# A change to a kernel

A Trainium2 kernel in Tile for eight cores. Each change is traced through the code before it is run; then its result is given, and at the end why.

## The inputs

From the reference program:

~~~python
kernel_name = 'mk_vit_tower_d1_tok_img1024_r4_0c5a11'
~~~

The reference program's inputs, by name, type and shape, before any split over the cores:

~~~text
x: bfloat16 [16, 3, 96, 96]
L0_tok_weight: bfloat16 [256, 768]
L0_tok_class_token: bfloat16 [1, 1, 256]
L0_tok_pos_embedding: bfloat16 [1, 1, 256]
L0_attn_Wqkv: bfloat16 [256, 768]
L0_attn_Wout: bfloat16 [256, 256]
L0_attn_bout: bfloat16 [256]
L0_ffn_w_q: bfloat16 [256, 512]
L0_ffn_w_k: bfloat16 [256, 512]
L0_ffn_w_gate: bfloat16 [256, 64]
L0_ffn_value_experts: bfloat16 [8, 8, 256, 64]
L0_ffn_output_experts: bfloat16 [8, 8, 64, 256]
~~~

## The kernel

This version passes the check below.

~~~python
import numpy as np
import ml_dtypes
from concourse import bass, mybir
BF = mybir.dt.bfloat16
F32 = mybir.dt.float32
ALU = mybir.AluOpType
ACT = mybir.ActivationFunctionType
AX = mybir.AxisListType
NEG = -1.0e30
MAGIC = 12582912.0
P = 37
T = 74
def input_shard_spec():
    return {"x": (("core_a", "core_b", "hbm"), None, None, None)}
def _consts():
    bf = ml_dtypes.bfloat16
    def pack(items):
        cols, parts, off = {}, [], 0
        for name, a in items:
            full = np.zeros((128, a.shape[1]), np.float32)
            full[: a.shape[0]] = a
            cols[name] = (off, a.shape[0], a.shape[1])
            off += a.shape[1]
            parts.append(full)
        return np.concatenate(parts, 1).astype(bf), cols
    perm = np.zeros((72, 72))
    for b in range(2):
        for c in range(3):
            for h in range(6):
                for s in range(2):
                    perm[b * 36 + c * 12 + h * 2 + s, (c * 2 + s) * 12 + b * 6 + h] = 1
    a_items = [("perm", perm), ("eye6", np.eye(6)), ("ident", np.eye(128))]
    i2 = np.zeros((P, 128))
    i2[:, :P] = np.eye(P)
    i2[:, 64 : 64 + P] = np.eye(P)
    k = np.arange(P)
    onesb = np.zeros((128, 128))
    onesb[:P, :P] = 1
    onesb[64 : 64 + P, 64 : 64 + P] = 1
    i2x = np.zeros((128, P))
    i2x[:P] = np.eye(P)
    i2x[64 : 64 + P] = np.eye(P)
    swp = np.zeros((128, 128))
    for r in range(128):
        swp[r ^ 1, r] = 1
    sel = np.zeros((2, 128, 128))
    for u in range(2):
        for q in range(128):
            sel[u, 2 * (q % 64) + u, q] = 1
    l2 = np.zeros((2, T))
    l2[0] = 1
    l2[1, 0] = 1
    l2[1, P] = 1
    b_items = [
        ("i2", i2),
        ("mkq", np.where(k[:, None] > k[None, :], NEG, 0.0)),
        ("mqk", np.where(k[None, :] > k[:, None], NEG, 0.0)),
        ("onesb", onesb),
        ("i2x", i2x),
        ("swp", swp),
        ("sel0", sel[0]),
        ("sel1", sel[1]),
        ("l2", l2),
        ("rev", np.tile(8.0 - np.arange(8), (128, 1))),
    ]
    ca, acols = pack(a_items)
    i = np.arange(8, dtype=np.float32)
    theta = np.power(np.float32(10000.0), np.float32(-2.0) * (i - np.float32(1.0)) / np.float32(16)).astype(np.float32)
    ang = np.arange(P, dtype=np.float32)[:, None] * theta[None, :]
    cos, sin = np.cos(ang), np.sin(ang)
    r = np.arange(128)
    pair = (r % 16) // 2
    sgn = np.where(r % 2 == 0, -1.0, 1.0)
    ct = np.tile(cos[:, pair].T, (1, 2))
    st = np.tile((sin[:, pair] * sgn[None, :]).T, (1, 2))
    cs = np.where((r % 32 < 16)[:, None], ct, st)
    cb, bcols = pack(b_items + [("ct", ct), ("st", st), ("cs", cs)])
    return ca, acols, cb, bcols
def kernel(tc, ins, outs):
    nc = tc.nc
    ca_np, acols, cb_np, bcols = _consts()
    ca_d = nc.inline_tensor(ca_np, name="ca_const")
    cb_d = nc.inline_tensor(cb_np, name="cb_const")
    x = ins["x"]
    with (
        tc.sbuf_pool(name="sb", bufs=1) as sb,
        tc.psum_pool(name="ps", bufs=1) as pp,
    ):
      with tc.manual_schedule():
        def ps(name, shape, bank, dt=F32):
            return pp.tile(shape, dt, name=name, offset=bank * 2048)
        def st(name, shape, dt=BF):
            return sb.tile(shape, dt, name=name)
        mm = nc.tensor.matmul
        V_ = nc.vector
        S_ = nc.scalar
        G_ = nc.gpsimd
        X = st("X", [72, 768])
        CA = st("CA", list(ca_np.shape))
        W = st("W", [128, 2, 768])
        Wqkv = st("Wqkv", [128, 2, 768])
        R2 = st("R2", [2, 256])
        CB = st("CB", list(cb_np.shape))
        Wo = st("Wo", [128, 4, 256])
        Bo = st("Bo", [1, 256])
        Wg = st("Wg", [128, 2, 64])
        Wq = st("Wq", [128, 2, 512])
        Wk = st("Wk", [128, 2, 512])
        V = st("V", [128, 4, 8, 4, 64])
        V2 = st("V2", [128, 4, 4, 4, 128])
        O = st("O", [128, 32, 256])
        S_.preload_act_table_set("natural_log_exp_and_others")
        dma = nc.sync.dma_start
        tw = ins["L0_tok_weight"].rearrange("(c p) n -> p c n", c=2)
        wor = ins["L0_attn_Wout"].rearrange("(c j r) n -> j r c n", j=4, r=16)
        vr = ins["L0_ffn_value_experts"].rearrange("e h (p c) k -> e p h (c k)", c=4)
        orr = ins["L0_ffn_output_experts"].rearrange("e (g h) k d -> g (h k) e d", h=2)
        Ov = O[:].rearrange("p (g e) d -> p g e d", g=4)
        pc = lambda n: ins[n].rearrange("(p c) n -> p c n", c=2)
        def load_v(e):
            dma(out=V[64 * (e % 2) : 64 * (e % 2) + 64, e // 2].rearrange("p h c k -> p h (c k)"), in_=vr[e])
        def load_wo(j):
            dma(out=Wo[32 * j : 32 * j + 16], in_=wor[j])
        dma(out=X[:], in_=x.rearrange("b c (h s p) w -> (b c h s) (p w)", s=2, p=8))
        S_.dma_start(out=CA[:], in_=ca_d[:, :])
        dma(out=W[:, 0], in_=tw[:, 0])
        S_.dma_start(out=W[:, 1], in_=tw[:, 1])
        wz = st("wz", [128, 512])
        V_.memset(wz[:, 0:256].bitcast(F32), 0.0)
        V_.memset(wz[:, 256:512].bitcast(F32), 0.0)
        onef = st("onef", [128, 128], F32)
        G_.memset(onef[:], 1.0)
        ones = st("ones", [128, 128])
        G_.memset(ones[:], 1.0)
        oneb = st("oneb", [128, 128])
        G_.memset(oneb[:], 1.0 / 256)
        eps6 = st("eps6", [128, 2], F32)
        G_.memset(eps6[:, 0:1], 1e-6)
        G_.memset(eps6[:, 1:2], 1e-5)
        xTs, sqs = [], []
        for i in range(2):
            xT = st(f"xT{i}", [128, 2, 2, 64])
            G_.memset(xT[:, :, :, 36:64].bitcast(F32), 0.0)
            xTs.append(xT)
            sqs.append(st(f"sq{i}", [128, 2, 2, 64]))
        v1 = st("v1", [128, 272])
        G_.memset(v1[:, 256:272], 0.0)
        G_.memset(Wo[:].bitcast(F32), 0.0)
        dma(out=Wqkv[:], in_=pc("L0_attn_Wqkv"))
        dma(out=CB[:], in_=cb_d[:, :])
        dma(out=R2[0:1, :], in_=ins["L0_tok_pos_embedding"][0])
        dma(out=R2[1:2, :], in_=ins["L0_tok_class_token"][0])
        dma(out=Wq[:], in_=pc("L0_ffn_w_q"))
        load_wo(0)
        load_wo(1)
        dma(out=Wk[:], in_=pc("L0_ffn_w_k"))
        load_wo(2)
        load_wo(3)
        load_v(0)
        dma(out=Bo[:], in_=ins["L0_attn_bout"].rearrange("(o n) -> o n", o=1))
        dma(out=Wg[:], in_=pc("L0_ffn_w_gate"))
        for e in range(1, 8):
            load_v(e)
        for g in range(4):
            dma(out=Ov[:, g], in_=orr[g])
        def ca(name, rows=None, hi=None):
            o, r, n = acols[name]
            return CA[0 : (rows or r), o : o + (hi or n)]
        def cb(name, rows=None):
            o, r, n = bcols[name]
            return CB[0 : (rows or r), o : o + n]
        ident = ca("ident")
        warm = ps("warm", [128, 512], 5)
        def fill(n, cols=512):
            for _ in range(n):
                mm(warm[:, 0:cols], lhsT=wz[:, 0:128], rhs=wz[:, 0:cols], start=True, stop=True)
        A = st("A", [72, 6])
        X2 = st("X2", [72, 6, 128])
        Xw = X[:].rearrange("r (p w q) -> r w p q", p=8, w=6)
        X2w = X2[:].rearrange("r w (p q) -> r w p q", p=8)
        V_.tensor_reduce(out=A[:], in_=Xw, axis=AX.XY, op=ALU.max, apply_absolute_value=True)
        S_.copy(out=X2w[:, 0:4], in_=Xw[:, 0:4])
        G_.tensor_copy(out=X2w[:, 4:6], in_=Xw[:, 4:6])
        idp = st("idp", [64, 64, 2])
        G_.tensor_copy(out=idp[:], in_=ca("ident", rows=64, hi=64).unsqueeze(2).broadcast_to([64, 64, 2]))
        psA = ps("psA", [6, 72], 3, BF)
        psX = ps("psX", [128, 6, 72], 2, BF)
        psU = ps("psU", [128, 1], 6)
        psW = [ps("psW0", [128, 3, 256], 0, BF), ps("psW1", [128, 3, 256], 1, BF)]
        psB = ps("psB", [128, 2, 6, 12], 4)
        WA = st("WA", [128, 2, 768])
        U16 = mybir.dt.uint16
        def wabs(c):
            V_.tensor_scalar(out=WA[:, c].bitcast(U16), in0=W[:, c].bitcast(U16), scalar1=0x7FFF, scalar2=None, op0=ALU.bitwise_and)
        def wsum(c):
            for g in range(6):
                mm(psU[:], lhsT=WA[:, c, g * 128 : g * 128 + 128], rhs=ones[:, 0:1], start=(c == 0 and g == 0), stop=(c == 1 and g == 5))
        def wtrans(c, gs):
            for g in gs:
                ch, s = g // 2, g % 2
                src = W[:, c, s * 384 : (s + 1) * 384].rearrange("o (n t) -> o t n", t=3)[:, ch]
                nc.tensor.transpose(out=psW[g // 3][:, g % 3, c * 128 : (c + 1) * 128], in_=src, identity=ident)
        fill(6)
        fill(1, 256)
        nc.tensor.transpose(out=psA[:], in_=A[:], identity=ca("perm"))
        for w in range(6):
            nc.tensor.transpose(out=psX[:, w], in_=X2[:, w], identity=ca("perm"))
        wabs(0)
        wtrans(0, range(6))
        M = st("M", [6, 12])
        V_.tensor_reduce(out=M[:], in_=psA[:].rearrange("w (g n) -> w n g", g=6), axis=AX.X, op=ALU.max)
        XS = st("XS", [128, 6, 72])
        S_.copy(out=XS[:], in_=psX[:])
        XTs = st("XTs", [128, 6, 72])
        Ms = st("Ms", [6, 2, 12], F32)
        V_.tensor_scalar(out=Ms[:, 1], in0=M[:], scalar1=1e-8, scalar2=1.0 / 127.0, op0=ALU.max, op1=ALU.mult)
        wabs(1)
        V_.reciprocal(out=Ms[:, 0], in_=Ms[:, 1])
        D = st("D", [6, 2, 6, 12], F32)
        def dexp(u, eng):
            eng.tensor_tensor(
                out=D[:, u], in0=Ms[:, u].unsqueeze(1).broadcast_to([6, 6, 12]),
                in1=ca("eye6").unsqueeze(2).broadcast_to([6, 6, 12]), op=ALU.mult,
            )
        def bcast(u):
            mm(psB[:, u].rearrange("p w n -> p (w n)"), lhsT=onef[0:6, :], rhs=D[:, u].rearrange("r w n -> r (w n)"), start=True, stop=True)
        dexp(0, V_)
        dexp(1, G_)
        V_.tensor_tensor(out=XTs[:], in0=XS[:], in1=XS[:], op=ALU.mult)
        wsum(0)
        wsum(1)
        bcast(0)
        asum = st("asum", [128, 1], F32)
        V_.tensor_copy(out=asum[:], in_=psU[:])
        MS = ps("MS", [128, 512], 2)
        psS, psM2 = MS[:, 128:129], MS[:, 0:72]
        wtrans(1, range(3))
        mm(psS, lhsT=onef[:], rhs=asum[:], start=True, stop=True)
        wtrans(1, range(3, 6))
        for g in range(6):
            mm(psM2.rearrange("p (w n) -> p w n", w=6), lhsT=ones[:], rhs=XTs[:].rearrange("p w (g n) -> p g w n", g=6)[:, g], start=(g == 0), stop=(g == 5))
        r0 = st("r0", [128, 72], F32)
        S_.activation(out=r0[:], in_=psM2, func=ACT.Ln, scale=1.0 / 768.0, bias=eps6[:, 0:1])
        S_.activation(out=r0[:], in_=r0[:], func=ACT.Exp, scale=-0.5)
        th = st("th", [128, 3], F32)
        nw = 1.0 / (256 * 768)
        U32 = mybir.dt.uint32
        Y = st("Y", [128, 6, 72], F32)
        V_.tensor_tensor(
            out=Y[:].rearrange("p g (n w) -> p w g n", w=6),
            in0=XS[:].rearrange("p w (g n) -> p w g n", g=6),
            in1=psB[:, 0].unsqueeze(2).broadcast_to([128, 6, 6, 12]),
            op=ALU.mult,
        )
        V_.tensor_scalar(out=th[:, 0:1], in0=psS, scalar1=0.5 * nw, scalar2=0.5e-5, op0=ALU.mult, op1=ALU.max)
        V_.tensor_scalar(out=th[:, 1:2], in0=psS, scalar1=-0.5 * nw, scalar2=-0.5e-5, op0=ALU.mult, op1=ALU.min)
        V_.tensor_scalar(out=th[:, 2:3], in0=psS, scalar1=0.5 * nw, scalar2=0.5e-5, op0=ALU.mult, op1=ALU.max)
        V_.tensor_scalar(out=th[:, 0:2].bitcast(U32), in0=th[:, 0:2].bitcast(U32), scalar1=1, scalar2=None, op0=ALU.bitwise_or)
        V_.tensor_scalar(out=Y[:], in0=Y[:], scalar1=MAGIC, scalar2=MAGIC - 128.0, op0=ALU.add, op1=ALU.max)
        XTq = st("XTq", [128, 6, 72])
        V_.tensor_scalar(out=XTq[:], in0=Y[:], scalar1=MAGIC + 127.0, scalar2=MAGIC, op0=ALU.min, op1=ALU.subtract)
        WT = st("WT", [128, 3, 256])
        G1 = st("G1", [128, 6, 256])
        G2 = st("G2", [128, 6, 256])
        S_.copy(out=WT[:], in_=psW[0][:])
        S_.activation(out=G1[:, 3:5], in_=psW[1][:, 0:2], func=ACT.Sign, bias=th[:, 1:2])
        S_.activation(out=G2[:, 3:5], in_=psW[1][:, 0:2], func=ACT.Sign, bias=th[:, 0:1])
        fill(4)
        bcast(1)
        psC = ps("psC", [128, 2, T], 3)
        for c in range(2):
            mm(psC[:, c], lhsT=R2[:].rearrange("r (o c) -> r c o", c=2)[:, c], rhs=cb("l2"), start=True, stop=True)
        hb = st("hb", [128, 2, T])
        h1 = st("h1", [128, 2, T], F32)
        psP = ps("psP", [128, 2, 512], 6)
        def tproj(G, gs, first=False, last=False):
            for g in gs:
                for c in range(2):
                    mm(psP[:, c, 0:72], lhsT=G[:, g].rearrange("p (o c) -> p c o", c=2)[:, c], rhs=XTq[:, g],
                       start=(first and g == gs[0]), stop=(last and g == gs[-1]))
        fill(2)
        V_.tensor_scalar(out=G1[:, 0:3], in0=WT[:], scalar1=th[:, 0:1], scalar2=2.0, op0=ALU.is_gt, op1=ALU.mult)
        V_.tensor_scalar(out=G2[:, 0:3], in0=WT[:], scalar1=th[:, 1:2], scalar2=-2.0, op0=ALU.is_lt, op1=ALU.mult)
        V_.tensor_scalar(out=G1[:, 5], in0=psW[1][:, 2], scalar1=th[:, 0:1], scalar2=2.0, op0=ALU.is_gt, op1=ALU.mult)
        V_.tensor_scalar(out=G2[:, 5], in0=psW[1][:, 2], scalar1=th[:, 1:2], scalar2=-2.0, op0=ALU.is_lt, op1=ALU.mult)
        tproj(G1, (0, 1, 2), first=True)
        tproj(G1, (3, 4))
        tproj(G2, (0, 1, 2))
        tproj(G1, (5,))
        tproj(G2, (3, 4))
        tproj(G2, (5,), last=True)
        S_.copy(out=h1[:], in_=psC[:])
        S_.copy(out=hb[:], in_=psC[:])
        dq = st("dq", [128, 72], F32)
        V_.scalar_tensor_tensor(
            out=dq[:].rearrange("p (n w) -> p w n", w=6), in0=psB[:, 1], scalar=th[:, 2:3],
            in1=r0[:].rearrange("p (w n) -> p w n", w=6), op0=ALU.mult, op1=ALU.mult,
        )
        fill(2)
        tp = st("tp", [128, 2, 72], F32)
        V_.tensor_tensor(out=tp[:], in0=psP[:, :, 0:72], in1=dq[:].unsqueeze(1).broadcast_to([128, 2, 72]), op=ALU.mult)
        pv = lambda t: t[:].rearrange("p c (b t) -> p c b t", b=2)[:, :, :, 1:P]
        tpv = tp[:].rearrange("p c (b t) -> p c b t", b=2)
        V_.tensor_tensor(out=pv(hb), in0=tpv, in1=pv(h1), op=ALU.add)
        WX = [st(f"WX{i}", [128, 2, 4, 4, 32]) for i in range(2)]
        def pad(dst, half, src_off, swap):
            d = dst[:].rearrange("p c m j (f r) -> p c f (m j) r", f=2)[:, :, half]
            w = Wqkv[:, :, src_off : src_off + 256].rearrange("p c (h r) -> p c h r", h=16)
            if not swap:
                G_.tensor_copy(out=d, in_=w)
            else:
                d = d.rearrange("p c h (i t) -> p c t h i", t=2)
                w = w.rearrange("p c h (i t) -> p c t h i", t=2)
                for c in range(2):
                    for t in range(2):
                        G_.tensor_copy(out=d[:, c, t], in_=w[:, c, 1 - t])
        pad(WX[1], 0, 256, False)
        pad(WX[1], 1, 256, False)
        pad(WX[0], 0, 0, False)
        pad(WX[0], 1, 0, True)
        Z = st("Z", [64, 64, 64])
        G_.tensor_copy(out=Z[:].bitcast(F32), in_=idp[:].bitcast(F32).broadcast_to([64, 64, 32]))
        gv = st("gv", [128, 32, 2, 64])
        G_.memset(gv[:].rearrange("p i b t -> p (i b) t")[:, :, 36:64].bitcast(F32), 0.0)
        for a in range(4):
            for u in range(2):
                G_.tensor_copy(
                    out=V2[:, a].bitcast(F32).rearrange("p c f (u k) -> p c f u k", u=2)[:, :, :, u],
                    in_=V[:, a].bitcast(F32).rearrange("p (c u) f k -> p c u f k", u=2)[:, :, u],
                )
        def ln_center(h, i, bank):
            psm = ps(f"psm{i}", [128, T], bank)
            for c in range(2):
                mm(psm[:], lhsT=oneb[:], rhs=h[:, c], start=(c == 0), stop=(c == 1))
            V_.tensor_tensor(
                out=xTs[i][:, :, :, 0:P], in0=h[:].rearrange("p c (b t) -> p c b t", b=2),
                in1=psm[:].rearrange("p (b t) -> p b t", b=2).unsqueeze(1).broadcast_to([128, 2, 2, P]), op=ALU.subtract,
            )
            V_.tensor_tensor(out=sqs[i][:], in0=xTs[i][:], in1=xTs[i][:], op=ALU.mult)
        def ln_var(i, bank):
            sq = sqs[i]
            psv = ps(f"psvr{i}", [128, T + 1], bank)
            for c in range(2):
                mm(psv[:, 0:T].rearrange("p (b t) -> p b t", b=2), lhsT=oneb[:], rhs=sq[:, c, :, 0:P], start=(c == 0), stop=(c == 1))
            for c in range(2):
                mm(psv[:, T : T + 1], lhsT=sq[:, c].rearrange("p b t -> p (b t)"), rhs=oneb[:, 0:1], start=(c == 0), stop=(c == 1))
            return psv
        def ln_rstd(psv, i):
            rs = st(f"rs{i}", [128, T + 1], F32)
            S_.activation(out=rs[:], in_=psv[:], func=ACT.Ln, bias=eps6[:, 1:2])
            S_.activation(out=rs[:], in_=rs[:], func=ACT.Exp, scale=-0.5)
            return rs
        fill(2)
        ln_center(hb, 0, 0)
        V_.tensor_tensor(out=pv(h1), in0=tpv, in1=pv(h1), op=ALU.add)
        xT = xTs[0]
        xTf = [xT[:, c].rearrange("p b t -> p (b t)") for c in range(2)]
        xTt = [xT[:, c, :, 0:P] for c in range(2)]
        fl = lambda t: t[:].rearrange("p m b t -> p m (b t)")
        psK = ps("psK", [128, 4, T], 2)
        psQ = ps("psQ", [128, 4, T], 3)
        psKs = ps("psKs", [128, 4, T], 4)
        def proj(dst, lhs, rhs):
            for m in range(4):
                for c in range(2):
                    mm(dst[:, m].rearrange("p (b t) -> p b t", b=2), lhsT=lhs(m, c), rhs=rhs[c], start=(c == 0), stop=(c == 1))
        wx = lambda W_: (lambda m, c: W_[:, c, m].rearrange("p j r -> p (j r)"))
        fill(2)
        proj(psK, wx(WX[1]), xTt)
        psvr0 = ln_var(0, 1)
        proj(psQ, wx(WX[0]), xTt)
        qu = st("qu", [128, 4, 2, P])
        ku = st("ku", [128, 4, 2, P])
        qr = st("qr", [128, 4, 2, P])
        kr = st("kr", [128, 4, 2, P])
        m1 = st("m1", [128, 4, 2, P])
        m2 = st("m2", [128, 4, 2, P])
        r25 = st("r25", [128, 1], F32)
        tab = lambda n: cb(n).unsqueeze(1).broadcast_to([128, 4, T])
        S_.copy(out=fl(ku), in_=psK[:])
        rs = ln_rstd(psvr0, 0)
        mm(psKs[:], lhsT=cb("swp"), rhs=fl(ku), start=True, stop=True)
        V_.tensor_tensor(out=fl(m1), in0=fl(ku), in1=tab("ct"), op=ALU.mult)
        V_.tensor_tensor(out=fl(qu), in0=psQ[:], in1=rs[:, 0:T].unsqueeze(1).broadcast_to([128, 4, T]), op=ALU.mult)
        V_.tensor_scalar(out=r25[:], in0=rs[:, T : T + 1], scalar1=0.25, scalar2=None, op0=ALU.mult)
        V_.tensor_tensor(out=fl(m2), in0=psKs[:], in1=tab("st"), op=ALU.mult)
        V_.tensor_tensor(out=kr[:], in0=m1[:], in1=m2[:], op=ALU.add)
        V_.tensor_tensor(out=fl(qr), in0=fl(qu), in1=tab("cs"), op=ALU.mult)
        fill(2)
        psV = ps("psV", [128, 256], 2)
        for c in range(2):
            mm(psV[:], lhsT=xTf[c], rhs=Wqkv[:, c, 512:768], start=(c == 0), stop=(c == 1))
        S_.activation(out=v1[:, 0:256], in_=psV[:], func=ACT.Copy, scale=rs[:, T : T + 1])
        zer = wz[:, 0:148].rearrange("p (m n) -> p m n", m=4)
        mask = cb("mkq", rows=128).unsqueeze(1).broadcast_to([128, 4, P])
        def pair(name, bank):
            t = ps(name, [128, 2, 512], bank)
            return t, [t[:, i, 0:148].rearrange("p (m n) -> p m n", m=4) for i in range(2)]
        def init(tv, rhs):
            for v in tv:
                mm(v, lhsT=cb("i2", rows=128), rhs=rhs, start=True, stop=False, skip_group_check=True)
        def scores(tvs, q, k, K, js):
            for c in range(4):
                for j, tv in zip(js, tvs):
                    for b in range(2):
                        mm(tv[b * 64 : b * 64 + P, c], lhsT=k[32 * j : 32 * j + K, c, b], rhs=q[32 * j : 32 * j + K, c, b],
                           start=False, stop=(c == 3 and b == 1), skip_group_check=True)
        def expo(e, i, t):
            S_.activation(out=e[:, 2 * i : 2 * i + 2].rearrange("p j m n -> p j (m n)"), in_=t[:, :, 0:148], func=ACT.Exp, scale=r25[:])
        eu = st("eu", [128, 4, 4, P])
        er = st("er", [128, 4, 4, P])
        suA, suAv = pair("suA", 6)
        suB, suBv = pair("suB", 0)
        init(suAv, zer)
        init(suBv, zer)
        fill(3)
        scores(suAv + suBv, qu, ku, 16, range(4))
        expo(eu, 0, suA)
        expo(eu, 1, suB)
        srA, srAv = pair("srA", 2)
        init(srAv, mask)
        fill(1)
        scores(srAv, qr, kr, 32, (0, 1))
        expo(er, 0, srA)
        srB, srBv = pair("srB", 6)
        init(srBv, mask)
        scores(srBv, qr, kr, 32, (2, 3))
        expo(er, 1, srB)
        psD = ps("psD", [128, 2, 512], 0)
        for j in range(4):
            for b in range(2):
                r = slice(b * 64, b * 64 + P)
                mm(psD[32 * j : 32 * j + 32, b, 0:148], lhsT=ones[r, 0:32], rhs=eu[r, j].rearrange("p m n -> p (m n)"), start=True, stop=True, skip_group_check=True)
        rd = st("rd", [128, 2, 148], F32)
        S_.activation(out=rd[:], in_=psD[:, :, 0:148], func=ACT.Ln)
        S_.activation(out=rd[:], in_=rd[:], func=ACT.Exp, scale=-1.0)
        psY = ps("psY", [128, 2, 512], 2)
        fill(1)
        for j2 in range(2):
            for c in range(4):
                for j in (2 * j2, 2 * j2 + 1):
                    for b in range(2):
                        r = slice(b * 64, b * 64 + P)
                        hd = 4 * c + j
                        mm(psY[32 * j : 32 * j + 32, b, c * P : c * P + P], lhsT=v1[r, 16 * hd : 16 * hd + 32], rhs=er[r, j, c], start=True, stop=True, skip_group_check=True)
        yT = st("yT", [128, 4, 2, P])
        V_.tensor_tensor(
            out=yT[:].rearrange("p c b t -> p b c t"), in0=psY[:, :, 0:148].rearrange("p b (c t) -> p b c t", c=4),
            in1=rd[:].rearrange("p b (c t) -> p b c t", c=4), op=ALU.mult,
        )
        psO = ps("psO", [128, 2, 512], 6)
        for c in range(2):
            mm(psO[:, c, 0:T], lhsT=Bo[:].rearrange("r (o c) -> r c o", c=2)[:, c], rhs=ones[0:1, 0:T], start=True, stop=False)
        fill(3)
        for c in range(2):
            for m in range(4):
                mm(psO[:, c, 0:T], lhsT=Wo[:, m].rearrange("p (o c) -> p c o", c=2)[:, c], rhs=yT[:, m].rearrange("p b t -> p (b t)"), start=False, stop=(m == 3))
        hb2 = st("hb2", [128, 2, T])
        h2 = st("h2", [128, 2, T], F32)
        V_.tensor_tensor(out=hb2[:], in0=psO[:, :, 0:T], in1=h1[:], op=ALU.add)
        fill(2)
        ln_center(hb2, 1, 0)
        x2 = xTs[1]
        x2f = [x2[:, c].rearrange("p b t -> p (b t)") for c in range(2)]
        x2t = [x2[:, c, :, 0:P] for c in range(2)]
        psG = ps("psG", [128, 8, 8], 1)
        psq = ps("psq", [128, 4, T], 2)
        psk = ps("psk", [128, 4, T], 3)
        psx = ps("psx", [128, 4, T], 5)
        fill(2)
        for c in range(2):
            mm(psG[:], lhsT=x2f[c], rhs=Wg[:, c], start=(c == 0), stop=(c == 1))
        for f in range(4):
            mm(psx[:, f].rearrange("p (b t) -> p b t", b=2), lhsT=cb(f"sel{f // 2}"), rhs=x2t[f % 2], start=True, stop=True)
        psvr1 = ln_var(1, 4)
        proj(psq, lambda m, c: Wq[:, c, m * 128 : (m + 1) * 128], x2t)
        proj(psk, lambda m, c: Wk[:, c, m * 128 : (m + 1) * 128], x2t)
        x4 = st("x4", [128, 4, T])
        S_.copy(out=x4[:], in_=psx[:])
        rs2 = ln_rstd(psvr1, 1)
        ml = st("ml", [128, 8], F32)
        eq = st("eq", [128, 8, 8], F32)
        key = st("key", [128, 8, 8], F32)
        m8 = st("m8", [128, 8], F32)
        ge = st("ge", [128, 8], F32)
        gm = st("gm", [128, 4, 8, 2])
        q2 = st("q2", [128, 4, 2, P])
        k2 = st("k2", [128, 4, 2, P])
        rb = rs2[:, 0:T].unsqueeze(1).broadcast_to([128, 4, T])
        V_.tensor_reduce(out=ml[:], in_=psG[:], axis=AX.X, op=ALU.max)
        V_.tensor_tensor(out=eq[:], in0=psG[:], in1=ml[:].unsqueeze(2).broadcast_to([128, 8, 8]), op=ALU.subtract)
        V_.tensor_tensor(out=h2[:], in0=psO[:, :, 0:T], in1=h1[:], op=ALU.add)
        V_.scalar_tensor_tensor(out=key[:], in0=eq[:], scalar=0.0, in1=cb("rev").unsqueeze(1).broadcast_to([128, 8, 8]), op0=ALU.is_ge, op1=ALU.mult)
        V_.tensor_scalar(out=ge[:], in0=ml[:], scalar1=rs2[:, T : T + 1], scalar2=-1.0, op0=ALU.mult, op1=ALU.mult)
        V_.tensor_reduce(out=m8[:], in_=key[:], axis=AX.X, op=ALU.max)
        S_.activation(out=ge[:], in_=ge[:], func=ACT.Exp)
        V_.tensor_tensor(out=eq[:], in0=key[:], in1=m8[:].unsqueeze(2).broadcast_to([128, 8, 8]), op=ALU.is_equal)
        V_.tensor_scalar(out=ge[:], in0=ge[:], scalar1=1.0, scalar2=None, op0=ALU.add)
        V_.reciprocal(out=ge[:], in_=ge[:])
        V_.tensor_tensor(out=gm[:].rearrange("p c e t -> p c t e"), in0=eq[:].rearrange("p (c t) e -> p c t e", t=2), in1=ge[:].rearrange("p (c t) -> p c t", t=2).unsqueeze(3).broadcast_to([128, 4, 2, 8]), op=ALU.mult)
        V_.tensor_tensor(out=fl(q2), in0=psq[:], in1=rb, op=ALU.mult)
        V_.tensor_tensor(out=fl(k2), in0=psk[:], in1=rb, op=ALU.mult)
        exp_of = lambda i: i // 8 * 8 + 2 * (i % 4) + i // 4 % 2
        vt = st("vt", [128, 32, T])
        gB = st("gB", [128, 32, T])
        vals = st("vals", [128, 4, 128])
        oT = st("oT", [128, 4, 2, P])
        GO = st("GO", [128, 32, T])
        ea = st("ea", [128, 2, 4, P])
        rd2 = st("rd2", [128, 2, 148], F32)
        gT = st("gT", [64, T])
        nm = st("nm", [128, 2, 4])
        DD = st("DD", [128, 2, 4, P])
        def values(c, bank):
            t = ps(f"psvt{c}", [128, 8, 128], bank)
            for a in range(4):
                for f in range(4):
                    for rho in range(2):
                        mm(t[:, 4 * rho + a, 0:T], lhsT=V2[64 * rho : 64 * rho + 64, a, c, f],
                           rhs=x4[64 * rho : 64 * rho + 64, f], start=(f == 0), stop=(f == 3), skip_group_check=True)
            return t
        def vevac(eng, c, t):
            eng(out=vt[:, 8 * c : 8 * c + 8], in_=t[:, :, 0:T])
        def gates(blk):
            t = ps(f"psgb{blk}", [128, 4, 128], (4, 5)[blk % 2])
            i0 = blk * 4
            for i in range(4):
                e = exp_of(i0 + i)
                mm(t[:, i, 0:T], lhsT=Z[:, 2 * e : 2 * e + 2].rearrange("r a k -> r (a k)"), rhs=gT[:], start=True, stop=True)
            S_.copy(out=gB[:, i0 : i0 + 4], in_=t[:, :, 0:T])
        bt = lambda ap: ap.rearrange("p i (b t) -> p i b t", b=2)
        def gated(blk, eng):
            i0 = blk * 4
            eng.tensor_tensor(out=gv[:, i0 : i0 + 4, :, 0:P], in0=bt(vt[:, i0 : i0 + 4]), in1=bt(gB[:, i0 : i0 + 4]), op=ALU.mult)
        def esum(c):
            psE = ps(f"psE{c}", [128, 128], 0)
            for i in range(8):
                mm(psE[:], lhsT=gv[:, 8 * c + i].rearrange("p b t -> p (b t)"), rhs=ident, start=(i == 0), stop=(i == 7))
            S_.activation(out=vals[:, c], in_=psE[:], func=ACT.Copy, scale=rs2[:, T : T + 1])
        def combine(c, eng):
            V_.tensor_tensor(out=oT[:, c], in0=pso[c][:, :, 0:P], in1=rd2[:, :, c * P : c * P + P], op=ALU.mult)
            eng.tensor_tensor(out=GO[:, c * 8 : c * 8 + 8], in0=gB[:, c * 8 : c * 8 + 8], in1=oT[:, c].rearrange("p b t -> p (b t)").unsqueeze(1).broadcast_to([128, 8, T]), op=ALU.mult)
        def project(c):
            for u in range(2):
                for i in range(8 * c, 8 * c + 8):
                    mm(psF[:, u], lhsT=O[:, exp_of(i)].rearrange("p (d c) -> p c d", c=2)[:, u], rhs=GO[:, i], start=(i == 8), stop=(i == 31), skip_group_check=True)
        t0 = values(0, 0)
        vevac(S_.copy, 0, t0)
        t1 = values(1, 6)
        psGT = ps("psGT", [64, 2, 64], 4, BF)
        nc.tensor.transpose(out=psGT[:].rearrange("p b t -> p (b t)"), in_=gm[:].rearrange("p c e t -> p (c e t)"), identity=ident)
        S_.copy(out=gT[:].rearrange("p (b t) -> p b t", b=2), in_=psGT[:, :, 0:P])
        gates(0)
        gates(1)
        gated(0, G_)
        vevac(S_.copy, 1, t1)
        t2 = values(2, 0)
        ss = ps("ss", [128, 2, 512], 2)
        sv = lambda p, o: ss[:, p, o : o + 148].rearrange("p (m n) -> p m n", m=4)
        for o, m, lhs, rhs in ((0, "mqk", q2, k2), (148, "mkq", k2, q2)):
            for p in range(2):
                mm(sv(p, o), lhsT=cb("i2", rows=128), rhs=cb(m, rows=128).unsqueeze(1).broadcast_to([128, 4, P]), start=True, stop=False, skip_group_check=True)
            for c in range(4):
                for p in range(2):
                    for b in range(2):
                        mm(sv(p, o)[b * 64 : b * 64 + P, c], lhsT=lhs[64 * p : 64 * p + 64, c, b], rhs=rhs[64 * p : 64 * p + 64, c, b],
                           start=False, stop=(o == 0 and c == 3 and b == 1), skip_group_check=True)
        gated(1, V_)
        V_.tensor_reduce(out=nm[:], in_=ss[:, :, 0:148].rearrange("p f (m n) -> p f m n", m=4), axis=AX.X, op=ALU.max, negate=True)
        G_.tensor_tensor(
            out=DD[:].rearrange("p f c n -> p (f c) n"), in0=cb("i2x").unsqueeze(1).broadcast_to([128, 8, P]),
            in1=nm[:].rearrange("p f c -> p (f c)").unsqueeze(2).broadcast_to([128, 8, P]), op=ALU.mult,
        )
        gates(2)
        gates(3)
        gated(2, G_)
        gated(3, V_)
        t3 = values(3, 6)
        for p in range(2):
            mm(sv(p, 148), lhsT=cb("onesb"), rhs=DD[:, p], start=False, stop=True, skip_group_check=True)
        S_.activation(out=ea[:].rearrange("p f m n -> p f (m n)"), in_=ss[:, :, 148:296], func=ACT.Exp, scale=0.125)
        vevac(S_.copy, 2, t2)
        vevac(V_.tensor_copy, 3, t3)
        esum(0)
        gates(4)
        gates(5)
        gated(4, V_)
        gated(5, V_)
        psd = ps("psd", [128, 2, 512], 2)
        for p in range(2):
            for b in range(2):
                r = slice(b * 64, b * 64 + P)
                mm(psd[64 * p : 64 * p + 64, b, 0:148], lhsT=ones[r, 0:64], rhs=ea[r, p].rearrange("p m n -> p (m n)"), start=True, stop=True, skip_group_check=True)
        S_.activation(out=rd2[:], in_=psd[:, :, 0:148], func=ACT.Ln)
        S_.activation(out=rd2[:], in_=rd2[:], func=ACT.Exp, scale=-1.0)
        pso = {}
        def attend(c):
            pso[c] = ps(f"pso{c}", [128, 2, 512], (6, 2)[c % 2])
            for p in range(2):
                for b in range(2):
                    r = slice(b * 64, b * 64 + P)
                    mm(pso[c][64 * p : 64 * p + 64, b, 0:P], lhsT=vals[r, c, 64 * p : 64 * p + 64], rhs=ea[r, p, c], start=True, stop=True, skip_group_check=True)
        psF = ps("psF", [128, 2, 512], 4)[:, :, 0:T]
        attend(0)
        esum(1)
        gates(6)
        gates(7)
        combine(0, G_)
        attend(1)
        gated(6, V_)
        gated(7, V_)
        esum(2)
        combine(1, V_)
        attend(2)
        esum(3)
        combine(2, V_)
        project(1)
        attend(3)
        project(2)
        combine(3, V_)
        project(0)
        project(3)
        resT = st("resT", [128, 2, T])
        V_.tensor_tensor(out=resT[:], in0=psF, in1=h2[:], op=ALU.add)
        psR = ps("psR", [T, 2, 128], 6, BF)
        for u in range(2):
            nc.tensor.transpose(out=psR[:, u], in_=resT[:, u], identity=ident)
        res = st("res", [T, 256])
        S_.copy(out=res[:].rearrange("t (d c) -> t c d", c=2), in_=psR[:])
      every = st("every", [T, 8, 256])
      with tc.collective(replica_groups=[list(range(8))], shared_outs=[every[:]], sems=1) as cc:
          (recv,) = cc.sems
          inc = cc.remote_dma_broadcast_einops(every[:], res[:], remote_sem=recv, repeat="R p f -> S p R f")
          cc.wait_inc(recv, inc, acquire=[every[:]])
      ov = outs[0].rearrange("(r b) t d -> (b t) r d", b=2)
      nc.sync.dma_start(out=ov[:, 0:4], in_=every[:, 0:4])
      S_.dma_start(out=ov[:, 4:8], in_=every[:, 4:8])
~~~

## The check

Each version is built for the chip and then run in the instruction-level simulator with its race detector on. The run must end, and the outputs must be finite and agree with the reference within bounds. A version can fail by a data race, a semaphore race, a deadlock, NaN or inf, wrong values, a read of memory that it has not written, or a refusal by the build. The simulator fills memory that was never written with NaN and refuses most reads of bytes that still belong to an earlier tile. Tile gives a tile its slot at its first write; tiles of one tag take their slots in the order in which the code first writes them, while other ready work may be reordered; a deadlock over slots is found when the kernel is built.

## Change 1, to the kernel above

~~~diff
--- before.py
+++ after.py
@@ -181,8 +181,11 @@
         V_.tensor_reduce(out=A[:], in_=Xw, axis=AX.XY, op=ALU.max, apply_absolute_value=True)
         S_.copy(out=X2w[:, 0:4], in_=Xw[:, 0:4])
         G_.tensor_copy(out=X2w[:, 4:6], in_=Xw[:, 4:6])
-        idp = st("idp", [64, 64, 2])
-        G_.tensor_copy(out=idp[:], in_=ca("ident", rows=64, hi=64).unsqueeze(2).broadcast_to([64, 64, 2]))
+        idp = st("idp", [128, 64, 2])
+        o = acols["ident"][0]
+        for u in range(2):
+            r = slice(64 * u, 64 * u + 64)
+            G_.tensor_copy(out=idp[r], in_=CA[r, o + 64 * u : o + 64 * u + 64].unsqueeze(2).broadcast_to([64, 64, 2]))
         psA = ps("psA", [6, 72], 3, BF)
         psX = ps("psX", [128, 6, 72], 2, BF)
         psU = ps("psU", [128, 1], 6)
@@ -201,7 +204,7 @@
                 src = W[:, c, s * 384 : (s + 1) * 384].rearrange("o (n t) -> o t n", t=3)[:, ch]
                 nc.tensor.transpose(out=psW[g // 3][:, g % 3, c * 128 : (c + 1) * 128], in_=src, identity=ident)
         fill(6)
-        fill(1, 256)
+        fill(1, 128)
         nc.tensor.transpose(out=psA[:], in_=A[:], identity=ca("perm"))
         for w in range(6):
             nc.tensor.transpose(out=psX[:, w], in_=X2[:, w], identity=ca("perm"))
@@ -233,15 +236,14 @@
         asum = st("asum", [128, 1], F32)
         V_.tensor_copy(out=asum[:], in_=psU[:])
         MS = ps("MS", [128, 512], 2)
-        psS, psM2 = MS[:, 128:129], MS[:, 0:72]
+        psM2 = MS[:, 0:72]
+        psS = ps("psS", [128, 1], 3)[:]
         wtrans(1, range(3))
         mm(psS, lhsT=onef[:], rhs=asum[:], start=True, stop=True)
         wtrans(1, range(3, 6))
         for g in range(6):
             mm(psM2.rearrange("p (w n) -> p w n", w=6), lhsT=ones[:], rhs=XTs[:].rearrange("p w (g n) -> p g w n", g=6)[:, g], start=(g == 0), stop=(g == 5))
         r0 = st("r0", [128, 72], F32)
-        S_.activation(out=r0[:], in_=psM2, func=ACT.Ln, scale=1.0 / 768.0, bias=eps6[:, 0:1])
-        S_.activation(out=r0[:], in_=r0[:], func=ACT.Exp, scale=-0.5)
         th = st("th", [128, 3], F32)
         nw = 1.0 / (256 * 768)
         U32 = mybir.dt.uint32
@@ -264,7 +266,9 @@
         G2 = st("G2", [128, 6, 256])
         S_.copy(out=WT[:], in_=psW[0][:])
         S_.activation(out=G1[:, 3:5], in_=psW[1][:, 0:2], func=ACT.Sign, bias=th[:, 1:2])
+        S_.activation(out=r0[:], in_=psM2, func=ACT.Ln, scale=1.0 / 768.0, bias=eps6[:, 0:1])
         S_.activation(out=G2[:, 3:5], in_=psW[1][:, 0:2], func=ACT.Sign, bias=th[:, 0:1])
+        S_.activation(out=r0[:], in_=r0[:], func=ACT.Exp, scale=-0.5)
         fill(4)
         bcast(1)
         psC = ps("psC", [128, 2, T], 3)
@@ -318,10 +322,11 @@
         pad(WX[1], 1, 256, False)
         pad(WX[0], 0, 0, False)
         pad(WX[0], 1, 0, True)
-        Z = st("Z", [64, 64, 64])
-        G_.tensor_copy(out=Z[:].bitcast(F32), in_=idp[:].bitcast(F32).broadcast_to([64, 64, 32]))
-        gv = st("gv", [128, 32, 2, 64])
-        G_.memset(gv[:].rearrange("p i b t -> p (i b) t")[:, :, 36:64].bitcast(F32), 0.0)
+        Z = st("Z", [128, 64, 64])
+        G_.tensor_copy(out=Z[:].bitcast(F32), in_=idp[:].bitcast(F32).broadcast_to([128, 64, 32]))
+        gv = st("gv", [128, 32, T])
+        gs = st("gs", [128, 16, 2, 64])
+        G_.memset(gs[:].rearrange("p i b t -> p (i b) t")[:, :, 36:64].bitcast(F32), 0.0)
         for a in range(4):
             for u in range(2):
                 G_.tensor_copy(
@@ -413,13 +418,11 @@
         suB, suBv = pair("suB", 0)
         init(suAv, zer)
         init(suBv, zer)
-        fill(3)
         scores(suAv + suBv, qu, ku, 16, range(4))
         expo(eu, 0, suA)
         expo(eu, 1, suB)
         srA, srAv = pair("srA", 2)
         init(srAv, mask)
-        fill(1)
         scores(srAv, qr, kr, 32, (0, 1))
         expo(er, 0, srA)
         srB, srBv = pair("srB", 6)
@@ -432,8 +435,9 @@
                 r = slice(b * 64, b * 64 + P)
                 mm(psD[32 * j : 32 * j + 32, b, 0:148], lhsT=ones[r, 0:32], rhs=eu[r, j].rearrange("p m n -> p (m n)"), start=True, stop=True, skip_group_check=True)
         rd = st("rd", [128, 2, 148], F32)
-        S_.activation(out=rd[:], in_=psD[:, :, 0:148], func=ACT.Ln)
-        S_.activation(out=rd[:], in_=rd[:], func=ACT.Exp, scale=-1.0)
+        V_.reciprocal(out=rd[:, 0], in_=psD[:, 0, 0:148])
+        S_.activation(out=rd[:, 1], in_=psD[:, 1, 0:148], func=ACT.Ln)
+        S_.activation(out=rd[:, 1], in_=rd[:, 1], func=ACT.Exp, scale=-1.0)
         psY = ps("psY", [128, 2, 512], 2)
         fill(1)
         for j2 in range(2):
@@ -476,8 +480,10 @@
         proj(psq, lambda m, c: Wq[:, c, m * 128 : (m + 1) * 128], x2t)
         proj(psk, lambda m, c: Wk[:, c, m * 128 : (m + 1) * 128], x2t)
         x4 = st("x4", [128, 4, T])
+        rs2 = st("rs2", [128, T + 1], F32)
+        S_.activation(out=rs2[:], in_=psvr1[:], func=ACT.Ln, bias=eps6[:, 1:2])
         S_.copy(out=x4[:], in_=psx[:])
-        rs2 = ln_rstd(psvr1, 1)
+        S_.activation(out=rs2[:], in_=rs2[:], func=ACT.Exp, scale=-0.5)
         ml = st("ml", [128, 8], F32)
         eq = st("eq", [128, 8, 8], F32)
         key = st("key", [128, 8, 8], F32)
@@ -487,19 +493,18 @@
         q2 = st("q2", [128, 4, 2, P])
         k2 = st("k2", [128, 4, 2, P])
         rb = rs2[:, 0:T].unsqueeze(1).broadcast_to([128, 4, T])
-        V_.tensor_reduce(out=ml[:], in_=psG[:], axis=AX.X, op=ALU.max)
-        V_.tensor_tensor(out=eq[:], in0=psG[:], in1=ml[:].unsqueeze(2).broadcast_to([128, 8, 8]), op=ALU.subtract)
+        V_.tensor_reduce(out=ml[:], in_=psG[:], axis=AX.X, op=ALU.max, negate=True)
+        V_.tensor_tensor(out=eq[:], in0=psG[:], in1=ml[:].unsqueeze(2).broadcast_to([128, 8, 8]), op=ALU.add)
+        V_.scalar_tensor_tensor(out=key[:], in0=eq[:], scalar=0.0, in1=cb("rev").unsqueeze(1).broadcast_to([128, 8, 8]), op0=ALU.is_ge, op1=ALU.mult)
+        V_.tensor_reduce(out=m8[:], in_=key[:], axis=AX.X, op=ALU.max)
+        V_.tensor_tensor(out=eq[:], in0=key[:], in1=m8[:].unsqueeze(2).broadcast_to([128, 8, 8]), op=ALU.is_equal)
+        S_.activation(out=ge[:], in_=ml[:], func=ACT.Exp, scale=rs2[:, T : T + 1])
+        S_.activation(out=ge[:], in_=ge[:], func=ACT.Ln, bias=onef[:, 0:1])
+        S_.activation(out=ge[:], in_=ge[:], func=ACT.Exp, scale=-1.0)
+        V_.tensor_tensor(out=fl(q2), in0=psq[:], in1=rb, op=ALU.mult)
+        V_.tensor_tensor(out=gm[:].rearrange("p c e t -> p c t e"), in0=eq[:].rearrange("p (c t) e -> p c t e", t=2), in1=ge[:].rearrange("p (c t) -> p c t", t=2).unsqueeze(3).broadcast_to([128, 4, 2, 8]), op=ALU.mult)
+        V_.tensor_tensor(out=fl(k2), in0=psk[:], in1=rb, op=ALU.mult)
         V_.tensor_tensor(out=h2[:], in0=psO[:, :, 0:T], in1=h1[:], op=ALU.add)
-        V_.scalar_tensor_tensor(out=key[:], in0=eq[:], scalar=0.0, in1=cb("rev").unsqueeze(1).broadcast_to([128, 8, 8]), op0=ALU.is_ge, op1=ALU.mult)
-        V_.tensor_scalar(out=ge[:], in0=ml[:], scalar1=rs2[:, T : T + 1], scalar2=-1.0, op0=ALU.mult, op1=ALU.mult)
-        V_.tensor_reduce(out=m8[:], in_=key[:], axis=AX.X, op=ALU.max)
-        S_.activation(out=ge[:], in_=ge[:], func=ACT.Exp)
-        V_.tensor_tensor(out=eq[:], in0=key[:], in1=m8[:].unsqueeze(2).broadcast_to([128, 8, 8]), op=ALU.is_equal)
-        V_.tensor_scalar(out=ge[:], in0=ge[:], scalar1=1.0, scalar2=None, op0=ALU.add)
-        V_.reciprocal(out=ge[:], in_=ge[:])
-        V_.tensor_tensor(out=gm[:].rearrange("p c e t -> p c t e"), in0=eq[:].rearrange("p (c t) e -> p c t e", t=2), in1=ge[:].rearrange("p (c t) -> p c t", t=2).unsqueeze(3).broadcast_to([128, 4, 2, 8]), op=ALU.mult)
-        V_.tensor_tensor(out=fl(q2), in0=psq[:], in1=rb, op=ALU.mult)
-        V_.tensor_tensor(out=fl(k2), in0=psk[:], in1=rb, op=ALU.mult)
         exp_of = lambda i: i // 8 * 8 + 2 * (i % 4) + i // 4 % 2
         vt = st("vt", [128, 32, T])
         gB = st("gB", [128, 32, T])
@@ -508,53 +513,72 @@
         GO = st("GO", [128, 32, T])
         ea = st("ea", [128, 2, 4, P])
         rd2 = st("rd2", [128, 2, 148], F32)
-        gT = st("gT", [64, T])
+        gT = st("gT", [128, T])
         nm = st("nm", [128, 2, 4])
         DD = st("DD", [128, 2, 4, P])
-        def values(c, bank):
-            t = ps(f"psvt{c}", [128, 8, 128], bank)
-            for a in range(4):
+        bt = lambda ap: ap.rearrange("p i (b t) -> p i b t", b=2)
+        def values(c, t, aa):
+            for a in aa:
                 for f in range(4):
                     for rho in range(2):
                         mm(t[:, 4 * rho + a, 0:T], lhsT=V2[64 * rho : 64 * rho + 64, a, c, f],
                            rhs=x4[64 * rho : 64 * rho + 64, f], start=(f == 0), stop=(f == 3), skip_group_check=True)
-            return t
         def vevac(eng, c, t):
             eng(out=vt[:, 8 * c : 8 * c + 8], in_=t[:, :, 0:T])
-        def gates(blk):
-            t = ps(f"psgb{blk}", [128, 4, 128], (4, 5)[blk % 2])
-            i0 = blk * 4
+        def gates(c):
+            t = [ps(f"psgb{c}{rho}", [128, 4, 128], 4 + rho) for rho in range(2)]
             for i in range(4):
-                e = exp_of(i0 + i)
-                mm(t[:, i, 0:T], lhsT=Z[:, 2 * e : 2 * e + 2].rearrange("r a k -> r (a k)"), rhs=gT[:], start=True, stop=True)
-            S_.copy(out=gB[:, i0 : i0 + 4], in_=t[:, :, 0:T])
-        bt = lambda ap: ap.rearrange("p i (b t) -> p i b t", b=2)
-        def gated(blk, eng):
-            i0 = blk * 4
-            eng.tensor_tensor(out=gv[:, i0 : i0 + 4, :, 0:P], in0=bt(vt[:, i0 : i0 + 4]), in1=bt(gB[:, i0 : i0 + 4]), op=ALU.mult)
+                for rho in range(2):
+                    e = exp_of(c * 8 + rho * 4 + i)
+                    r = slice(64 * rho, 64 * rho + 64)
+                    mm(t[rho][:, i, 0:T], lhsT=Z[r, 2 * e : 2 * e + 2].rearrange("r a k -> r (a k)"), rhs=gT[r], start=True, stop=True, skip_group_check=True)
+            for rho in range(2):
+                i0 = c * 8 + rho * 4
+                S_.copy(out=gB[:, i0 : i0 + 4], in_=t[rho][:, :, 0:T])
+        def gated(c, rho, eng):
+            i0 = c * 8 + rho * 4
+            eng.tensor_tensor(out=gv[:, i0 : i0 + 4], in0=vt[:, i0 : i0 + 4], in1=gB[:, i0 : i0 + 4], op=ALU.mult)
+        def gsum(c, eng):
+            i0 = c * 8
+            eng.tensor_tensor(out=gs[:, 4 * c : 4 * c + 4, :, 0:P], in0=bt(gv[:, i0 : i0 + 4]), in1=bt(gv[:, i0 + 4 : i0 + 8]), op=ALU.add)
         def esum(c):
-            psE = ps(f"psE{c}", [128, 128], 0)
-            for i in range(8):
-                mm(psE[:], lhsT=gv[:, 8 * c + i].rearrange("p b t -> p (b t)"), rhs=ident, start=(i == 0), stop=(i == 7))
+            psE = ps(f"psE{c}", [128, 128], c % 2)
+            for i in range(4):
+                mm(psE[:], lhsT=gs[:, 4 * c + i].rearrange("p b t -> p (b t)"), rhs=ident, start=(i == 0), stop=(i == 3))
             S_.activation(out=vals[:, c], in_=psE[:], func=ACT.Copy, scale=rs2[:, T : T + 1])
+        pso = {}
+        def attend(c):
+            pso[c] = ps(f"pso{c}", [128, 2, 512], (6, 2)[c % 2])
+            for p in range(2):
+                for b in range(2):
+                    r = slice(b * 64, b * 64 + P)
+                    mm(pso[c][64 * p : 64 * p + 64, b, 0:P], lhsT=vals[r, c, 64 * p : 64 * p + 64], rhs=ea[r, p, c], start=True, stop=True, skip_group_check=True)
         def combine(c, eng):
             V_.tensor_tensor(out=oT[:, c], in0=pso[c][:, :, 0:P], in1=rd2[:, :, c * P : c * P + P], op=ALU.mult)
             eng.tensor_tensor(out=GO[:, c * 8 : c * 8 + 8], in0=gB[:, c * 8 : c * 8 + 8], in1=oT[:, c].rearrange("p b t -> p (b t)").unsqueeze(1).broadcast_to([128, 8, T]), op=ALU.mult)
         def project(c):
             for u in range(2):
                 for i in range(8 * c, 8 * c + 8):
-                    mm(psF[:, u], lhsT=O[:, exp_of(i)].rearrange("p (d c) -> p c d", c=2)[:, u], rhs=GO[:, i], start=(i == 8), stop=(i == 31), skip_group_check=True)
-        t0 = values(0, 0)
+                    mm(psF[:, u], lhsT=O[:, exp_of(i)].rearrange("p (d c) -> p c d", c=2)[:, u], rhs=GO[:, i], start=(i == 0), stop=(i == 31), skip_group_check=True)
+        vp = lambda c, bank: ps(f"psvt{c}", [128, 8, 128], bank)
+        t0 = vp(0, 0)
+        values(0, t0, range(4))
         vevac(S_.copy, 0, t0)
-        t1 = values(1, 6)
-        psGT = ps("psGT", [64, 2, 64], 4, BF)
-        nc.tensor.transpose(out=psGT[:].rearrange("p b t -> p (b t)"), in_=gm[:].rearrange("p c e t -> p (c e t)"), identity=ident)
+        t1 = vp(1, 6)
+        values(1, t1, (0, 1))
+        psGT = ps("psGT", [128, 2, 64], 4)
+        for u in range(2):
+            mm(psGT[64 * u : 64 * u + 64].rearrange("p b t -> p (b t)"), lhsT=gm[:].rearrange("p c e t -> p (c e t)"), rhs=ident, start=True, stop=True, skip_group_check=True)
+        values(1, t1, (2, 3))
         S_.copy(out=gT[:].rearrange("p (b t) -> p b t", b=2), in_=psGT[:, :, 0:P])
+        vevac(V_.tensor_copy, 1, t1)
         gates(0)
-        gates(1)
-        gated(0, G_)
-        vevac(S_.copy, 1, t1)
-        t2 = values(2, 0)
+        gated(0, 0, V_)
+        gated(0, 1, V_)
+        gsum(0, V_)
+        t2 = vp(2, 0)
+        values(2, t2, range(4))
+        vevac(S_.copy, 2, t2)
         ss = ps("ss", [128, 2, 512], 2)
         sv = lambda p, o: ss[:, p, o : o + 148].rearrange("p (m n) -> p m n", m=4)
         for o, m, lhs, rhs in ((0, "mqk", q2, k2), (148, "mkq", k2, q2)):
@@ -565,27 +589,26 @@
                     for b in range(2):
                         mm(sv(p, o)[b * 64 : b * 64 + P, c], lhsT=lhs[64 * p : 64 * p + 64, c, b], rhs=rhs[64 * p : 64 * p + 64, c, b],
                            start=False, stop=(o == 0 and c == 3 and b == 1), skip_group_check=True)
-        gated(1, V_)
         V_.tensor_reduce(out=nm[:], in_=ss[:, :, 0:148].rearrange("p f (m n) -> p f m n", m=4), axis=AX.X, op=ALU.max, negate=True)
         G_.tensor_tensor(
             out=DD[:].rearrange("p f c n -> p (f c) n"), in0=cb("i2x").unsqueeze(1).broadcast_to([128, 8, P]),
             in1=nm[:].rearrange("p f c -> p (f c)").unsqueeze(2).broadcast_to([128, 8, P]), op=ALU.mult,
         )
-        gates(2)
-        gates(3)
-        gated(2, G_)
-        gated(3, V_)
-        t3 = values(3, 6)
+        gates(1)
+        gated(1, 0, V_)
+        gated(1, 1, V_)
+        gsum(1, V_)
+        t3 = vp(3, 6)
+        values(3, t3, range(4))
+        esum(0)
         for p in range(2):
             mm(sv(p, 148), lhsT=cb("onesb"), rhs=DD[:, p], start=False, stop=True, skip_group_check=True)
         S_.activation(out=ea[:].rearrange("p f m n -> p f (m n)"), in_=ss[:, :, 148:296], func=ACT.Exp, scale=0.125)
-        vevac(S_.copy, 2, t2)
         vevac(V_.tensor_copy, 3, t3)
-        esum(0)
-        gates(4)
-        gates(5)
-        gated(4, V_)
-        gated(5, V_)
+        gates(2)
+        esum(1)
+        gated(2, 0, G_)
+        gated(2, 1, V_)
         psd = ps("psd", [128, 2, 512], 2)
         for p in range(2):
             for b in range(2):
@@ -593,32 +616,26 @@
                 mm(psd[64 * p : 64 * p + 64, b, 0:148], lhsT=ones[r, 0:64], rhs=ea[r, p].rearrange("p m n -> p (m n)"), start=True, stop=True, skip_group_check=True)
         S_.activation(out=rd2[:], in_=psd[:, :, 0:148], func=ACT.Ln)
         S_.activation(out=rd2[:], in_=rd2[:], func=ACT.Exp, scale=-1.0)
-        pso = {}
-        def attend(c):
-            pso[c] = ps(f"pso{c}", [128, 2, 512], (6, 2)[c % 2])
-            for p in range(2):
-                for b in range(2):
-                    r = slice(b * 64, b * 64 + P)
-                    mm(pso[c][64 * p : 64 * p + 64, b, 0:P], lhsT=vals[r, c, 64 * p : 64 * p + 64], rhs=ea[r, p, c], start=True, stop=True, skip_group_check=True)
-        psF = ps("psF", [128, 2, 512], 4)[:, :, 0:T]
+        gates(3)
         attend(0)
-        esum(1)
-        gates(6)
-        gates(7)
-        combine(0, G_)
         attend(1)
-        gated(6, V_)
-        gated(7, V_)
+        gsum(2, V_)
+        gated(3, 0, V_)
+        gated(3, 1, V_)
+        gsum(3, V_)
+        combine(0, V_)
         esum(2)
+        esum(3)
         combine(1, V_)
+        psFt = ps("psF", [128, 2, 512], 4)
+        psF = psFt[:, :, 0:T]
+        project(0)
         attend(2)
-        esum(3)
+        attend(3)
         combine(2, V_)
         project(1)
-        attend(3)
+        combine(3, V_)
         project(2)
-        combine(3, V_)
-        project(0)
         project(3)
         resT = st("resT", [128, 2, T])
         V_.tensor_tensor(out=resT[:], in0=psF, in1=h2[:], op=ALU.add)
~~~

### Trace

1. Hunks in order.
 - `idp` grows to 128 partitions, filled by two Pool copies.
 - One warm-up fill is narrowed.
 - `psS` moves from bank 2 to its own tile in bank 3, and the `r0` activations move later on the scalar queue.
 - `Z` gets 128 rows. `gv` becomes dense `[128, 32, T]`, and `gs` is new, with zeroed pads.
 - Two `fill` calls go.
 - `rd` is split between vector and scalar.
 - `rs2` is built inline.
 - The gate arithmetic uses a negated `ml`, and `h2` moves.
 - `gT` gets 128 rows, and `psGT` becomes two matmuls in bank 4.
 - `gates` uses row halves into banks 4 and 5, `gsum` is added, and `esum` uses banks 0 and 1.
 - The tail order changes, and `project` starts at `i == 0`.

2. `idp` source. `o` is 72 + 6 = 78. For u=0, rows 0:64 read columns 78:142; for u=1, rows 64:128 read 142:206, and CA is 206 wide. Row 64+q, column 64+j of the identity is 1 exactly when q = j, so each half of `idp` is an eye. Bitcast to F32 gives `[128, 64, 1]`, which broadcasts to `[128, 64, 32]`, matching `Z` as F32. Every byte is written.

3. Does `psS` in bank 3 meet another tenant? `psA` (bank 3) is read by the `M` reduction, well before `mm(psS, ...)`, whose operand `asum` comes later on the same vector queue. `psC` (bank 3) is written after the three `th` operations that read `psS`; that overlap becomes a wait on earlier vector work, so no cycle forms. `psM2` stays alone in bank 2 until `psK`, and the moved `Ln` precedes `psK` in program order. `dq` still follows the `Exp` that completes `r0`. This closes.

4. `fill(1, 128)` slices written `wz`. Do the removed fills separate a K=128 `init` from row-tile `scores`? The first scores go to j=0..3, that is banks 6, 7, 0, 1, each row tile in its own bank. The Trainium skill says matmuls start and complete in program order, with row tiles of one bank as the exception; a full-height init shares rows with every tile, and within one `scores` call different row tiles never share a bank here. The fills carried no data.

5. `rd`. `psD` is `[128, 2, 512]` F32, so index 0 is bank 0 and index 1 is bank 1. Vector reads bank 0 while scalar reads bank 1, so no bank is shared. Each writes its own half of `rd`, and `yT` reads both halves. `1/x` equals `exp(-ln x)`.

6. Gate arithmetic. `ml` is now −max, and `eq = psG + ml` is zero at the maximum, so `is_ge` picks the same entries. The old `ge` was exp(−rs·max); the new one is Exp of `ml` with scale `rs2`, the same number. Then Ln with bias `onef[:, 0:1]` (1.0, F32) gives ln(1+e), and Exp with scale −1 gives 1/(1+e). `rs2` is completed on the scalar queue before `ge`. Padded tokens have zero logits and variance 0, so they stay finite through eps. `h2` reads `psO` (banks 6–7) before `vp(1, 6)` is first written, in code order.

7. `psGT`: for u=0,1 the output is partitions 64u:64u+64, `[64, 128]`, from `gm` `[128, 64]` and `ident`, giving gmᵀ in both halves. The two starts touch quadrants 0–1 and 2–3, so neither clears the other's bits; nothing accumulates. F32 output of 2·64·4 = 512 bytes fits bank 4. The old tenant `psvr1` was read by the `rs2` Ln. All 128 rows of `gT` are written.

8. `gates(c)`. For c=0, rho=0, i=0: e = 0, with Z rows 0:64, columns 0:2. For rho=1, i=0: index 4, e = 1, rows 64:128. For c=3, rho=1, i=3: index 31, e = 24+6+1 = 31, columns 62:64. Do the two row tiles collide in one bank? `t[rho]` is bank 4+rho, 4·128·4 = 2048 bytes each, so they never share one. Each column block is a single complete start/stop matmul. Refilling a bank waits for the scalar copy from it.

9. `gsum` adds `gv[i]` and `gv[i+4]` in bf16. Is precision lost? Gate rows 2e, 2e+1 of one c hold heads 2c and 2c+1, and `rev` breaks ties, so among the eight experts of a head only one gate is nonzero. The add is value plus zero, exact. `esum` then sums four blocks, the same eight terms. Tokens 36:64 of `gs` are zeroed and 0:37 overwritten, so the 128-wide `lhsT` is fully written. `gv` needs no pads, as only 74 columns are read.

10. Bank reuse in the tail.
 - `psvt2` (0–1) waits for `t0`'s scalar copy. `psE0` (bank 0) and `psE1` (bank 1) wait for `t2`'s copy, which is earlier in code; `psE2` and `psE3` follow the reads of 0 and 1.
 - `psvt3` (6–7) waits for the vector copy of `t1`; `pso0` waits for that of `t3`.
 - `ss` (2–3) follows `q2`/`k2`, `psd` follows `ea`, `pso1` follows `rd2`'s Ln.
 - `psF` (4–5) follows `gates(3)`'s copies.
 - `pso2` follows `combine(0)`, `pso3` follows `combine(1)`, and `psR` (bank 6) follows `combine(2)`.
 Every wait points backward in program order, so in-order queues cannot cycle. The `onesb` matmul still finds its bits set, since nothing else writes banks 2–3 between.

11. `project` runs 0, 1, 2, 3. The start at i=0 is first in each u bank and the stop at i=31 is last, so no later start clears a partial sum. Each `GO` block is written by its `combine` before its `project`: `combine(0)` precedes `project(0)`, and `combine(3)` precedes `project(3)`.

12. Names and space. `gs` as a tile does not clash with the `gs` parameters of `wtrans` and `tproj`, which are local. `psF` is assigned before `project` is called, and `pso` before `attend`. `gv` shrinks from 8192 to 4736 bytes and `gs` adds 4096, so growth is 640 bytes. Pool gains no PSUM operand: `gated(2, 0, G_)` reads `vt` and `gB` in SBUF.

13. No fault was found. The riskiest new access is the pair of K=64 row tiles in `gates`, closed by `4 + rho` as the bank; next is the bf16 `gsum`, closed by one-hot gates. The forecast is a pass.

Verdict before the run: it passes the check (chance of passing: 88 in 100).

### Result

The version passed the check.

## Why change 1 passed

A near version deadlocked:

~~~text
concourse.bass_interp.DeadlockException: Deadlock detected!
Tile psvt1_651 (needed by I-652, InstMatmult from kernel.py::523) is waiting for a slot of tag 'offset=12288 bytes=4096 bufs=1 align_bytes=32' of pool 'ps' (bufs=1); all of that tag's slots are held by psO_526.
If the tiles on a line above must be live at the same time, raise bufs= for their tag or give some of them another tag.
If tiles on the same bytes must be live at the same time, give one of them other bytes, for example with offset= or a larger ring window.
Core 0, ins I-653, InstMatmult from kernel.py::523 deadlocked waiting for instruction I-652, InstMatmult from kernel.py::523 to start in instruction I-653
[cut]
~~~

From that version to this one:

~~~diff
--- before.py
+++ after.py
@@ -505,4 +505,5 @@
         V_.tensor_tensor(out=gm[:].rearrange("p c e t -> p c t e"), in0=eq[:].rearrange("p (c t) e -> p c t e", t=2), in1=ge[:].rearrange("p (c t) -> p c t", t=2).unsqueeze(3).broadcast_to([128, 4, 2, 8]), op=ALU.mult)
         V_.tensor_tensor(out=fl(k2), in0=psk[:], in1=rb, op=ALU.mult)
+        V_.tensor_tensor(out=h2[:], in0=psO[:, :, 0:T], in1=h1[:], op=ALU.add)
         exp_of = lambda i: i // 8 * 8 + 2 * (i % 4) + i // 4 % 2
         vt = st("vt", [128, 32, T])
@@ -598,5 +599,4 @@
         gated(1, 1, V_)
         gsum(1, V_)
-        V_.tensor_tensor(out=h2[:], in0=psO[:, :, 0:T], in1=h1[:], op=ALU.add)
         t3 = vp(3, 6)
         values(3, t3, range(4))
~~~

The place most easily broken is the reuse of PSUM bytes from offset 12288, banks 6–7 of 2048 bytes each. `psO`, `[128, 2, 512]` F32, holds those 4096 bytes, and `psvt1` asks for the same bytes through `vp(1, 6)`. The pool has `bufs=1`, so `psvt1` gets its slot at its first matmul only once every reader of `psO` is done.

The last reader is the `h2` addition, `in0=psO[:, :, 0:T]`. In the passing version it stands right after `k2`, ahead of `values(1, t1, (0, 1))`, and needs only `psO` and `h1`, both made earlier.

In the near version that line stood after `gsum(1, V_)`. Vector would reach it only after `vevac(V_.tensor_copy, 1, t1)`, `gated` and `gsum`, which need the data of `psvt1`. The first matmul of `psvt1` waits for the release of `psO`, and that release waits behind work that needs `psvt1`. The message names this: `psvt1_651` waits for tag `offset=12288 bytes=4096 bufs=1`, held by `psO_526`. The rule comes from the message; the cycle through the vector queue is read from the code. The moved line is the only difference.

On a chip. No chip run of this version is shown, and a pass in the simulator leaves that open.

The trace in hindsight. Step 6 decided it: "`h2` reads `psO` (banks 6–7) before `vp(1, 6)` is first written, in code order". Step 10 omits this handover from its bank list but claims "Every wait points backward in program order", which holds with step 6.

Step 4 holds at "different row tiles never share a bank here": `scores` on `suA` puts j=0 in bank 6 and j=1 in bank 7, `sv(p, 148)` and `sv(p, 0)` lie in bank 2+p with row tile 64p, and each `attend` bank b takes p=0 and p=1 outputs from row tile 64b. So the statement holds for those places, and in `psY` the bank is also b, with rows starting at 64b. Read at each of these places alone, the words are true.

The pass settles the gate arithmetic and one-hot `gsum` doubts within the check's bounds.

To carry over. When a reader of a PSUM tile is moved later in a manually scheduled kernel with one slot per offset, check that it still precedes any same-engine work that writes or needs the next tile on those bytes.
